# Semaphore threshold for preparing edge-network activations in the streamed GNN message kernel

A Trainium2 kernel in raw Bass, reviewed for correctness before it was run.

## The reference

~~~python
import numpy as np
import jax
import jax.numpy as jnp
def _softmax(x, axis=-1):
    return jax.nn.softmax(x, axis=axis)
def _gelu(x):
    return jax.nn.gelu(x, approximate=True)
def _silu(x):
    return jax.nn.silu(x)
def _sigmoid(x):
    return jax.nn.sigmoid(x)
def _layernorm(x, axis=-1, eps=1e-05):
    m = jnp.mean(x, axis=axis, keepdims=True)
    v = jnp.var(x, axis=axis, keepdims=True)
    return (x - m) / jnp.sqrt(v + eps)
def _scatter_add(tgt, idx, src, axis=0):
    return tgt.at[idx].add(src)
def _segment_sum(src, seg, n):
    return jax.ops.segment_sum(src, seg, n)
kernel_name = 'mk_gnn_preln_d1_gnn_r32_d9c630'
def setup_inputs(seed: int=0):
    np.random.seed(seed)
    _w = jnp.asarray
    def _rec_inputs():
        import jax
        import jax.numpy as jnp
        _gk = jax.random.key(seed)
        x = -0.0003542 + 1 * jax.random.normal(jax.random.fold_in(_gk, 1), (500, 256), jnp.float32)
        _s = jax.random.randint(jax.random.fold_in(_gk, 2), (8000,), 0, 500, jnp.int32)
        _d = jax.random.randint(jax.random.fold_in(_gk, 3), (8000,), 0, 500, jnp.int32)
        _loop = jnp.arange(500, dtype=jnp.int32)
        src = jnp.concatenate([_s, _d, _loop])
        dst = jnp.concatenate([_d, _s, _loop])
        _o = jnp.argsort(dst, stable=True)
        src = src[_o]
        dst = dst[_o]
        edge_attr_128 = 4.82035e-05 + 0.999966 * jax.random.normal(jax.random.fold_in(_gk, 11), (16500, 128), jnp.float32)
        edge_weight = jax.random.uniform(jax.random.fold_in(_gk, 13), (16500,), jnp.float32, 0.0, 0.999951)
        return (x, src, dst, edge_attr_128, edge_weight)
    x, src, dst, edge_attr_128, edge_weight = _rec_inputs()
    def _L0_gnn_setup():
        import jax, jax.numpy as jnp
        import numpy as np
        BN_EPS = 1e-05
        def _bn(x, gamma, beta, mean, var):
            return (x - mean) / jnp.sqrt(var + BN_EPS) * gamma + beta
        key = jax.random.key(seed)
        ks = jax.random.split(key, 24)
        N, E = (500, 2000)
        D_IN, H, D_OUT, D_E, KH = (256, 64, 256, 128, 32)
        s = 0.05
        inp = {}
        inp['x'] = jax.random.normal(ks[0], (N, D_IN), jnp.float32)
        inp['edge_input'] = jax.random.normal(ks[1], (E, D_E), jnp.float32)
        inp['edge_list'] = jax.random.randint(ks[2], (E, 2), 0, N, jnp.int32)
        inp['edge_weight'] = jax.random.uniform(ks[3], (E,), jnp.float32)
        inp['w1'] = jax.random.normal(ks[4], (D_IN, H), jnp.float32) * s
        inp['b1'] = jax.random.normal(ks[5], (H,), jnp.float32) * s
        inp['kw1'] = jax.random.normal(ks[6], (D_E, KH), jnp.float32) * s
        inp['kb1'] = jax.random.normal(ks[7], (KH,), jnp.float32) * s
        inp['kw2'] = jax.random.normal(ks[8], (KH, (H + 1) * H), jnp.float32) * s
        inp['kb2'] = jax.random.normal(ks[9], ((H + 1) * H,), jnp.float32) * s
        inp['w2'] = jax.random.normal(ks[10], (H, D_OUT), jnp.float32) * s
        inp['b2'] = jax.random.normal(ks[11], (D_OUT,), jnp.float32) * s
        def bn_params(k, d):
            k1, k2, k3, k4 = jax.random.split(k, 4)
            g = 1.0 + jax.random.normal(k1, (d,), jnp.float32) * s
            b = jax.random.normal(k2, (d,), jnp.float32) * s
            m = jax.random.normal(k3, (d,), jnp.float32) * s
            v = 0.5 + jax.random.uniform(k4, (d,), jnp.float32)
            return (g, b, m, v)
        inp['g_in'], inp['be_in'], inp['m_in'], inp['v_in'] = bn_params(ks[12], D_IN)
        inp['g_msg'], inp['be_msg'], inp['m_msg'], inp['v_msg'] = bn_params(ks[13], H)
        inp['g_upd'], inp['be_upd'], inp['m_upd'], inp['v_upd'] = bn_params(ks[14], H)
        inp['g_out'], inp['be_out'], inp['m_out'], inp['v_out'] = bn_params(ks[15], D_OUT)
        return inp
    _L0_gnn_all = _L0_gnn_setup()
    _L0_gnn_in = {k: v for k, v in _L0_gnn_all.items() if k in ('w1', 'b1', 'kw1', 'kb1', 'kw2', 'kb2', 'w2', 'b2', 'g_in', 'be_in', 'm_in', 'v_in', 'g_msg', 'be_msg', 'm_msg', 'v_msg', 'g_upd', 'be_upd', 'm_upd', 'v_upd', 'g_out', 'be_out', 'm_out', 'v_out')}
    del _L0_gnn_all
    return {'x': x, 'src': src, 'dst': dst, 'edge_attr_128': edge_attr_128, 'edge_weight': edge_weight, 'L0_gnn_w1': _L0_gnn_in['w1'], 'L0_gnn_b1': _L0_gnn_in['b1'], 'L0_gnn_kw1': _L0_gnn_in['kw1'], 'L0_gnn_kb1': _L0_gnn_in['kb1'], 'L0_gnn_kw2': _L0_gnn_in['kw2'], 'L0_gnn_kb2': _L0_gnn_in['kb2'], 'L0_gnn_w2': _L0_gnn_in['w2'], 'L0_gnn_b2': _L0_gnn_in['b2'], 'L0_gnn_g_in': _L0_gnn_in['g_in'], 'L0_gnn_be_in': _L0_gnn_in['be_in'], 'L0_gnn_m_in': _L0_gnn_in['m_in'], 'L0_gnn_v_in': _L0_gnn_in['v_in'], 'L0_gnn_g_msg': _L0_gnn_in['g_msg'], 'L0_gnn_be_msg': _L0_gnn_in['be_msg'], 'L0_gnn_m_msg': _L0_gnn_in['m_msg'], 'L0_gnn_v_msg': _L0_gnn_in['v_msg'], 'L0_gnn_g_upd': _L0_gnn_in['g_upd'], 'L0_gnn_be_upd': _L0_gnn_in['be_upd'], 'L0_gnn_m_upd': _L0_gnn_in['m_upd'], 'L0_gnn_v_upd': _L0_gnn_in['v_upd'], 'L0_gnn_g_out': _L0_gnn_in['g_out'], 'L0_gnn_be_out': _L0_gnn_in['be_out'], 'L0_gnn_m_out': _L0_gnn_in['m_out'], 'L0_gnn_v_out': _L0_gnn_in['v_out']}
def reference(x, src, dst, edge_attr_128, edge_weight, L0_gnn_w1, L0_gnn_b1, L0_gnn_kw1, L0_gnn_kb1, L0_gnn_kw2, L0_gnn_kb2, L0_gnn_w2, L0_gnn_b2, L0_gnn_g_in, L0_gnn_be_in, L0_gnn_m_in, L0_gnn_v_in, L0_gnn_g_msg, L0_gnn_be_msg, L0_gnn_m_msg, L0_gnn_v_msg, L0_gnn_g_upd, L0_gnn_be_upd, L0_gnn_m_upd, L0_gnn_v_upd, L0_gnn_g_out, L0_gnn_be_out, L0_gnn_m_out, L0_gnn_v_out):
    import jax
    import jax.numpy as jnp
    def _L0_gnn_ref(x, edge_input, edge_list, edge_weight, w1, b1, kw1, kb1, kw2, kb2, w2, b2, g_in, be_in, m_in, v_in, g_msg, be_msg, m_msg, v_msg, g_upd, be_upd, m_upd, v_upd, g_out, be_out, m_out, v_out):
        import jax, jax.numpy as jnp
        import numpy as np
        BN_EPS = 1e-05
        def _bn(x, gamma, beta, mean, var):
            return (x - mean) / jnp.sqrt(var + BN_EPS) * gamma + beta
        N = x.shape[0]
        H = w1.shape[1]
        node_in = edge_list[:, 0]
        node_out = edge_list[:, 1]
        xn = _bn(x, g_in, be_in, m_in, v_in)
        layer_input = jax.nn.relu(xn)
        msg = layer_input[node_in] @ w1 + b1
        msg = jax.nn.relu(_bn(msg, g_msg, be_msg, m_msg, v_msg))
        kern = jax.nn.relu(edge_input @ kw1 + kb1) @ kw2 + kb2
        kern = kern.reshape(-1, H + 1, H)
        msg = jnp.einsum('ejk,ek->ej', kern[:, 1:, :], msg) + kern[:, 0, :]
        update = jax.ops.segment_sum(msg * edge_weight[:, None], node_out, num_segments=N)
        update = jax.nn.relu(_bn(update, g_upd, be_upd, m_upd, v_upd))
        out = update @ w2 + b2
        out = _bn(out, g_out, be_out, m_out, v_out)
        return out
    edge_index_t = jnp.stack([src, dst], axis=1)
    h = jnp.maximum(_layernorm(x, axis=-1), 0.0)
    x = x + _L0_gnn_ref(h, edge_attr_128, edge_index_t, edge_weight, L0_gnn_w1, L0_gnn_b1, L0_gnn_kw1, L0_gnn_kb1, L0_gnn_kw2, L0_gnn_kb2, L0_gnn_w2, L0_gnn_b2, L0_gnn_g_in, L0_gnn_be_in, L0_gnn_m_in, L0_gnn_v_in, L0_gnn_g_msg, L0_gnn_be_msg, L0_gnn_m_msg, L0_gnn_v_msg, L0_gnn_g_upd, L0_gnn_be_upd, L0_gnn_m_upd, L0_gnn_v_upd, L0_gnn_g_out, L0_gnn_be_out, L0_gnn_m_out, L0_gnn_v_out)
    return x
_drawn_inputs = setup_inputs
def setup_inputs(seed=0):
    import zlib
    import numpy as np
    out = dict(_drawn_inputs(seed))
    spreads = {}
    factors = {'L0_gnn_be_upd': 5.506, 'L0_gnn_m_upd': 5.249}
    for name, (base, spread) in spreads.items():
        noise = np.random.default_rng([zlib.crc32(name.encode()), seed]).standard_normal(out[name].shape)
        drawn = base * np.exp(spread * noise) if base else spread * noise
        out[name] = jnp.asarray(drawn.astype(out[name].dtype))
    for name, factor in factors.items():
        out[name] = (out[name] * factor).astype(out[name].dtype)
    return out
~~~

## The kernel before

This version deadlocked:

~~~text
DeadlockException: Deadlock detected!
simulate(): machine quiescent with 5 timeline(s) still parked — deadlock:
  core 0 I-1024: parked on SemWait { wait: SyncWait { sync_type: semaphore, id: 155, ant_name: Some("back_done"), wait_mode: sem_ge_imm, wait_value: Some(65), wait_reg: None }, receive_overhead_ns: 4 }
  core 0 I-116: parked on SemWait { wait: SyncWait { sync_type: semaphore, id: 165, ant_name: Some("out_ready"), wait_mode: sem_ge_imm, wait_value: Some(2), wait_reg: None }, receive_overhead_ns: 0 }
  core 0 I-2595: parked on SemWait { wait: SyncWait { sync_type: semaphore, id: 150, ant_name: Some("r_ready"), wait_mode: sem_ge_imm, wait_value: Some(33), wait_reg: None }, receive_overhead_ns: 11 }
  core 0 I-374: parked on SemWait { wait: SyncWait { sync_type: semaphore, id: 149, ant_name: Some("edge_taken"), wait_mode: sem_ge_imm, wait_value: Some(34), wait_reg: None }, receive_overhead_ns: 8 }
  core 0 I-4697: parked on SemWait { wait: SyncWait { sync_type: semaphore, id: 154, ant_name: Some("rhs_ready"), wait_mode: sem_ge_imm, wait_value: Some(33), wait_reg: None }, receive_overhead_ns: 12 }
  The program has branches, so an instruction said to be still to come may never run.
  Core 0: PL is stuck at I-374 (EventSemaphore, just before kernel.py:227): edge_taken (Sem149) is 33 and must be >= 34. Everything found on this core that adds to it has run; DVE I-2095 (TensorTensor, kernel.py:397) is the last in program order.
[cut]
~~~

~~~python
import concourse.bass as bass
from concourse import mybir
from contextlib import ExitStack
N, D, E, H, KH, DE = 500, 256, 16500, 64, 32, 128
P = 128
TILES = -(-E // P)
QT = 4
HT = QT // 2
GQ = 4
GT = QT * GQ
GROUPS = TILES // GT
assert TILES == GROUPS * GT + 1
FQUADS = GROUPS * GQ
QUADS = FQUADS + 1
PAIRS = 2 * FQUADS + 1
HALVES = 4
WIN = 2 * HALVES
C1 = KH + 1
RW = HALVES * C1
TW = RW + 2 * HALVES
CA = C1 + 2
AW = N // 2 + HALVES - 1
NC, NP = 4, N // 4
SWEEPS = -(-N // WIN)
EARLY = 2
LEAD = 3
BN_EPS = LN_EPS = 1e-5
MID = (WIN - 1) / 2
def gnn_kernel(nc, x, src_row, src_col, dst, tile_dst, w, ea_t, w1, kw1, kmat, kmat0, w2, cols, rows, const, out):
    fp32, bf16, fp16, i32, u32 = (mybir.dt.float32, mybir.dt.bfloat16, mybir.dt.float16, mybir.dt.int32,
                                  mybir.dt.uint32)
    ALU = mybir.AluOpType
    ACT = mybir.ActivationFunctionType
    AX = mybir.AxisListType
    ds = bass.ds
    table = nc.dram_tensor("m_table", (2 * N, P), fp32).ap()
    with ExitStack() as ctx:
        def sb(name, shape, dt=fp32):
            return ctx.enter_context(nc.sbuf_tensor(name, shape, dt))
        def pb(name, shape, dt=fp32):
            return ctx.enter_context(nc.psum_tensor(name, shape, dt))
        def sem(name):
            return ctx.enter_context(nc.semaphore(name))
        xs = sb("xs", [NP, 2, 2, D])
        srcb = sb("srcb", [P, FQUADS * HT * P], fp16)
        srce = sb("srce", [P, TILES], i32)
        dste = sb("dste", [P, TILES], i32)
        tile_i = sb("tile_i", [P, TILES], i32)
        we = sb("we", [P, TILES])
        ea = sb("ea", [P, LEAD + 1, GT * P])
        ea_last = sb("ea_last", [P, P])
        w1s = sb("w1s", [P, 2, H])
        kw1s = sb("kw1s", [P, KH])
        kbd = sb("kbd", [P, CA, P])
        w2s = sb("w2s", [P, D])
        colp = sb("colp", [P, 17])
        rowp = sb("rowp", [P, 5, D])
        kb1b = sb("kb1b", [P, KH])
        kb1n = sb("kb1n", [P, KH])
        cst = sb("cst", [P, P + 1])
        ident, pcol = cst[:, 0:P], cst[:, P:P + 1]
        var = sb("var", [P, 4])
        sd = sb("sd", [P, 4])
        rs = sb("rs", [P, 4])
        nt = sb("nt", [P, 4])
        scl = sb("scl", [P, 4])
        bia = sb("bia", [P, 4])
        varo = sb("varo", [P, D])
        sdo = sb("sdo", [P, D])
        rso = sb("rso", [P, D])
        nto = sb("nto", [P, D])
        w2e = sb("w2e", [P, D])
        xb = sb("xb", [NP, 2, 2, D])
        st = sb("st", [NP, NC, 6])
        mv = sb("mv", [NP, NC, 2])
        lv = sb("lv", [NP, NC])
        lsd = sb("lsd", [NP, NC])
        lrs = sb("lrs", [NP, NC])
        lnt = sb("lnt", [NP, NC])
        lnb = sb("lnb", [NP, NC])
        h = sb("h", [NP, NC, D])
        lit = sb("lit", [P, 2, N])
        mt = sb("mt", [H, N])
        m3 = sb("m3", [NP, NC, 3, H], bf16)
        mrem = sb("mrem", [NP, NC, H])
        mrem2 = sb("mrem2", [NP, NC, H])
        mtab = sb("mtab", [NP, NC, 2, P])
        nid = sb("nid", [P, NC])
        par_i = sb("par_i", [P, TILES], i32)
        tpar_i = sb("tpar_i", [P, TILES], i32)
        par = sb("par", [P, TILES, 2])
        src2 = sb("src2", [P, TILES], i32)
        base = sb("base", [P, TILES])
        half_f = sb("half_f", [1, TILES + 3])
        half_i = sb("half_i", [1, TILES + 3], i32)
        rel = sb("rel", [P, TILES])
        off = sb("off", [P, TILES])
        off2 = sb("off2", [P, TILES])
        worst = sb("worst", [P, 1])
        bad = sb("bad", [P, 1])
        ones = sb("ones", [P, 1])
        flag = sb("flag", [1, 1], i32)
        wsel = sb("wsel", [P, TILES, 2, HALVES])
        wa = sb("wa", [P, TILES, HALVES])
        rsb = sb("rsb", [P, TILES, KH])
        rq = sb("rq", [P, 2, QT, C1])
        oh = sb("oh", [NP, 2, NC, HT * P], bf16)
        sg = sb("sg", [P, GQ, HT, P])
        sm = sb("sm", [P, 2, HT, 2, H])
        gfix = sb("gfix", [P, GQ, HT], i32)
        rhs = sb("rhs", [P, 2, QT, C1, HALVES])
        prod = sb("prod", [P, GQ, HT, TW])
        am = sb("am", [P, CA, AW])
        updt = sb("updt", [P, N // 2])
        outs = sb("outs", [NP, 2, 2, D])
        pf = pb("pf", [P, 2, 512])
        pr = pb("pr", [P, 2, 512])
        pa = pb("pa", [P, 4, 512])
        ld = {k: sem("ld_" + k) for k in ("x", "src0", "src1", "srce", "dst", "tile", "w", "w1", "kw1", "k", "w2",
                                          "cols", "rows", "kb1", "cst", "ea_last")}
        ea_pre = [sem(f"ea_pre{i}") for i in range(LEAD)]
        ea_in = [sem(f"ea_in{i}") for i in range(GQ)]
        gathered = [sem(f"gathered{i}") for i in range(GQ)]
        dv = sem("dv")
        win_step = sem("win_step")
        cleared = sem("cleared")
        stats_ready = sem("stats_ready")
        roots_ready = sem("roots_ready")
        scales_ready = sem("scales_ready")
        h_ready = sem("h_ready")
        hT_ready = sem("hT_ready")
        li_ready = sem("li_ready")
        z_ready = sem("z_ready")
        mt_ready = sem("mt_ready")
        mT_ready = sem("mT_ready")
        m3_ready = sem("m3_ready")
        mtab_ready = sem("mtab_ready")
        table_sent = sem("table_sent")
        consts_ready = sem("consts_ready")
        bad_ready = sem("bad_ready")
        badsum_ready = sem("badsum_ready")
        flag_ready = sem("flag_ready")
        index_ready = sem("index_ready")
        index_fixed = sem("index_fixed")
        edge_done = sem("edge_done")
        edge_taken = sem("edge_taken")
        r_ready = sem("r_ready")
        onehot_ready = sem("onehot_ready")
        front_done = sem("front_done")
        sm_ready = sem("sm_ready")
        rhs_ready = sem("rhs_ready")
        back_done = sem("back_done")
        prod_ready = sem("prod_ready")
        added = sem("added")
        sweep_done = sem("sweep_done")
        a_final = sem("a_final")
        u_done = sem("u_done")
        updt_ready = sem("updt_ready")
        rows_ready = sem("rows_ready")
        w2e_ready = sem("w2e_ready")
        out_mm = sem("out_mm")
        out_ready = sem("out_ready")
        out_sent = sem("out_sent")
        block = ctx.enter_context(nc.Block())
        def sweeps(eng, sweep):
            sweep(0)
            eng.wait_ge(flag_ready, 1)
            missed = eng.value_load(flag[0:1, 0:1], min_val=0, max_val=P)
            with eng.If(missed > 0):
                with eng.Fori(1, SWEEPS + 1) as s:
                    eng.wait_ge(sweep_done, s)
                    sweep(s)
            eng.end_ifs()
        @block.sync
        def _(sp):
            sp.dma_start(xs[:], x.rearrange("(c p b) d -> p c b d", p=NP, b=2)).then_inc(ld["x"], 16)
            sp.dma_start(colp[:], cols).then_inc(ld["cols"], 16)
            sp.dma_start(cst[:], const).then_inc(ld["cst"], 16)
            sp.dma_start(kw1s[:], kw1).then_inc(ld["kw1"], 16)
            sp.dma_start(w1s[:], w1.rearrange("(a p) k -> p a k", p=P)).then_inc(ld["w1"], 16)
            for g in range(LEAD):
                sp.dma_start(ea[:, g, :], ea_t[:, g * GT * P:(g + 1) * GT * P]).then_inc(ea_pre[g], 16)
            sp.dma_start(ea_last[:], ea_t[:, (TILES - 1) * P:]).then_inc(ld["ea_last"], 16)
            def load_quad(g, q):
                col = g * (GT * P) + q * (QT * P)
                sp.dma_start(ea[:, LEAD, q * QT * P:(q + 1) * QT * P],
                             ea_t[:, ds(col, QT * P)]).then_inc(ea_in[q], 16)
            for q in range(GQ):
                load_quad(LEAD, q)
            sp.wait_ge(cleared, 2)
            for b in range(2):
                sp.dma_start(kbd[b * H:(b + 1) * H, 0:C1, b * H:(b + 1) * H], kmat).then_inc(ld["k"], 16)
                sp.dma_start(kbd[0:C1, C1 + b, b * H:(b + 1) * H], kmat0).then_inc(ld["k"], 16)
                sp.dma_start(w2s[b * H:(b + 1) * H, :], w2).then_inc(ld["w2"], 16)
            with sp.Fori(LEAD, GROUPS - 1) as g:
                for q in range(GQ):
                    sp.wait_ge(edge_done, g * GQ + (q + 2))
                    load_quad(g + 1, q)
            rows_of = out.rearrange("(c p b) d -> p c b d", p=NP, b=2)
            for c in range(2):
                sp.wait_ge(out_ready, 2 * c + 2)
                sp.dma_start(rows_of[:, c], outs[:, c]).then_inc(out_sent, 16)
            sp.wait_ge(out_sent, 32)
        @block.gpsimd
        def _(pool):
            half = LEAD * GQ * HT * P
            pool.dma_start(srcb[:, 0:half], src_row[:, 0:half].to_broadcast([P, half])).then_inc(ld["src0"], 16)
            pool.dma_start(srcb[:, half:],
                           src_row[:, half:].to_broadcast([P, FQUADS * HT * P - half])).then_inc(ld["src1"], 16)
            nc.gpsimd.memset(am[:], 0.0).then_inc(cleared, 1)
            nc.gpsimd.memset(kbd[:], 0.0).then_inc(cleared, 1)
            pool.wait_ge(consts_ready, 1)
            def sweep(s):
                q0, p0 = s * QUADS, s * PAIRS
                first_sweep = isinstance(s, int)
                def fix_indices(t0, qi, slot, tiles=HT, first=False):
                    if not first:
                        pool.wait_ge(back_done, p0 + 2 * (qi - 3) - 1)
                    nc.gpsimd.tensor_tensor(gfix[:, slot, 0:tiles], src2[:, ds(t0, tiles)], par_i[:, ds(t0, tiles)],
                                            ALU.add).then_inc(index_fixed, 1)
                def make_r(t0, qi, par, fixed, tiles=QT, first=False):
                    if first_sweep:
                        pool.wait_ge(edge_taken, qi + 2)
                    if not first:
                        pool.wait_ge(back_done, p0 + 2 * (qi - 1))
                    pool.wait_ge(index_fixed, q0 + fixed)
                    nc.gpsimd.tensor_tensor(rq[:, par, 0:tiles, 0:KH], rsb[:, ds(t0, tiles), :],
                                            kb1b[:].unsqueeze(1).to_broadcast([P, tiles, KH]),
                                            ALU.add).then_inc(r_ready, 1)
                def gather(slot, tiles=HT):
                    for t in range(tiles):
                        pool.indirect_dma_start(
                            out=sg[:, slot, t, :], out_offset=None, in_=table,
                            in_offset=bass.IndirectOffsetOnAxis(ap=gfix[:, slot, t:t + 1].bitcast(u32), axis=0)
                        ).then_inc(gathered[slot], 16)
                def group(g, first=False, last=False):
                    for q in range(GQ):
                        qi, t0 = g * GQ + q, g * GT + q * QT
                        slot, tiles = (q + 3) % GQ, HT
                        if last and q > 0:
                            tiles = 1 if q == 1 else 0
                        if tiles:
                            fix_indices(t0 + 3 * QT, qi + 3, slot, tiles, first and q == 0)
                        make_r(t0 + QT, qi + 1, (q + 1) % 2, qi + 4 if tiles else QUADS,
                               1 if last and q == GQ - 1 else QT, first and q == 0)
                        gather(slot, tiles)
                for q in range(GQ - 1):
                    fix_indices(q * QT, q, q, first=True)
                make_r(0, 0, 0, GQ - 1, first=True)
                if first_sweep:
                    pool.wait_ge(table_sent, 16)
                for q in range(GQ - 1):
                    gather(q)
                group(0, first=True)
                with pool.Fori(1, GROUPS - 1) as g:
                    group(g)
                group(GROUPS - 1, last=True)
            sweeps(pool, sweep)
        @block.scalar
        def _(act):
            act.dma_start(srce[:], src_col).then_inc(ld["srce"], 16)
            act.dma_start(dste[:], dst).then_inc(ld["dst"], 16)
            act.dma_start(tile_i[:], tile_dst.to_broadcast([P, TILES])).then_inc(ld["tile"], 16)
            act.dma_start(we[:], w).then_inc(ld["w"], 16)
            act.dma_start(kb1b[:], rows[:, 5 * D:].to_broadcast([P, KH])).then_inc(ld["kb1"], 16)
            act.dma_start(rowp[:].rearrange("p a d -> p (a d)"),
                          rows[:, 0:5 * D].to_broadcast([P, 5 * D])).then_inc(ld["rows"], 16)
            act.wait_ge(stats_ready, 1)
            nc.scalar.activation(lsd[:], lv[:], ACT.Sqrt)
            nc.scalar.activation(sd[:], var[:], ACT.Sqrt).then_inc(roots_ready, 1)
            act.wait_ge(scales_ready, 1)
            for c in range(NC):
                nc.scalar.activation(h[:, c, :], xs[:, c // 2, c % 2, :], ACT.Relu, scale=lrs[:, c:c + 1],
                                     bias=lnb[:, c:c + 1]).then_inc(h_ready, 1)
            act.wait_ge(scales_ready, 2)
            act.wait_ge(hT_ready, 1)
            for a in range(2):
                nc.scalar.activation(lit[:, a, :], pf[:, a, 0:N], ACT.Relu, scale=scl[:, a:a + 1],
                                     bias=bia[:, a:a + 1]).then_inc(li_ready, 1)
            act.wait_ge(z_ready, 1)
            nc.scalar.activation(mt[:], pa[0:H, 0, 0:N], ACT.Relu, scale=scl[0:H, 2:3],
                                 bias=bia[0:H, 2:3]).then_inc(mt_ready, 1)
            act.wait_ge(mtab_ready, 1)
            act.dma_start(table.rearrange("(c p b2 b) k -> p c (b2 b k)", c=2, b2=2, b=2),
                          mtab[:].rearrange("p (c b2) b k -> p c (b2 b k)", c=2)).then_inc(table_sent, 16)
            act.wait_ge(rows_ready, 1)
            nc.scalar.activation(sdo[:], varo[:], ACT.Sqrt).then_inc(roots_ready, 1)
            def sweep(s):
                f0, p0, t0 = s * FQUADS, s * PAIRS, s * TILES
                def place_messages(qi, tile, pq, first=False):
                    act.wait_ge(front_done, f0 + (qi + 1))
                    if not first:
                        act.wait_ge(back_done, p0 + 2 * (qi - 1))
                    for t in range(HT):
                        for b in range(2):
                            ins = nc.scalar.activation(sm[:, pq, t, b, :], pf[:, pq, t * H:(t + 1) * H], ACT.Copy,
                                                       scale=par[:, ds(tile + t, 1), b])
                    ins.then_inc(sm_ready, 1)
                def take_products(qi, q, h, tiles=HT, first=False):
                    act.wait_ge(back_done, p0 + 2 * qi + (h + 1))
                    if not first:
                        act.wait_ge(added, t0 + QT * (qi - 1))
                    slot = 2 * (q % 2) + h
                    nc.scalar.copy(prod[:, slot, 0:tiles, :].rearrange("p t n -> p (t n)"),
                                   pa[:, slot, 0:tiles * TW]).then_inc(prod_ready, 1)
                def group(g, first=False, last=False):
                    for q in range(GQ):
                        qi, tile = g * GQ + q, g * GT + q * QT
                        if not (last and q == GQ - 1):
                            place_messages(qi + 1, tile + QT + HT, (q + 1) % 2, first and q == 0)
                        for h in range(2):
                            take_products(qi, q, h, first=first and q < 2)
                place_messages(0, HT, 0, first=True)
                group(0, first=True)
                with act.Fori(1, GROUPS - 1) as g:
                    group(g)
                group(GROUPS - 1, last=True)
                take_products(FQUADS, GQ, 0, 1)
            act.wait_ge(index_ready, 1)
            sweeps(act, sweep)
            act.wait_ge(u_done, 1)
            nc.scalar.activation(updt[:], pr[:, 0, 0:N // 2], ACT.Relu, scale=scl[:, 3:4],
                                 bias=bia[:, 3:4]).then_inc(updt_ready, 1)
        @block.vector
        def _(dve):
            done = [0]
            def step(ins):
                done[0] += 1
                ins.then_inc(dv, 1)
                dve.wait_ge(dv, done[0])
            def inverse_root(r, s, v, t):
                step(nc.vector.reciprocal(r, s))
                step(nc.vector.tensor_tensor(t, r, r, ALU.mult))
                step(nc.vector.tensor_tensor(t, t, v, ALU.mult))
                step(nc.vector.tensor_scalar(t, t, -0.5, 1.5, ALU.mult, ALU.add))
                step(nc.vector.tensor_tensor(r, r, t, ALU.mult))
            dve.wait_ge(ld["x"], 16)
            for c in range(NC):
                ins = nc.vector.bn_stats(st[:, c, :], xs[:, c // 2, c % 2, :])
            step(ins)
            for c in range(NC):
                ins = nc.vector.bn_aggr(mv[:, c, :], st[:, c, :])
            step(ins)
            step(nc.vector.tensor_scalar_add(lv[:], mv[:, :, 1], LN_EPS))
            dve.wait_ge(ld["cols"], 16)
            nc.vector.tensor_scalar_add(var[:], colp[:, 12:16], BN_EPS).then_inc(stats_ready, 1)
            dve.wait_ge(roots_ready, 1)
            dve.wait_ge(stats_ready, 1)
            inverse_root(lrs[:], lsd[:], lv[:], lnt[:])
            step(nc.vector.tensor_tensor(lnb[:], mv[:, :, 0], lrs[:], ALU.mult))
            nc.vector.tensor_scalar_mul(lnb[:], lnb[:], -1.0).then_inc(scales_ready, 1)
            inverse_root(rs[:], sd[:], var[:], nt[:])
            step(nc.vector.tensor_tensor(scl[:], colp[:, 0:4], rs[:], ALU.mult))
            step(nc.vector.tensor_copy(nt[:], colp[:, 8:12]))
            step(nc.vector.tensor_tensor(nt[:, 2:3], colp[:, 10:11], colp[:, 16:17], ALU.subtract))
            step(nc.vector.tensor_tensor(nt[:], nt[:], scl[:], ALU.mult))
            nc.vector.tensor_tensor(bia[:], colp[:, 4:8], nt[:], ALU.subtract).then_inc(scales_ready, 1)
            dve.wait_ge(ld["cst"], 16)
            for c in range(NC):
                nc.vector.tensor_scalar(nid[:, c:c + 1], pcol, 2.0, float(2 * NP * (c // 2) + c % 2), ALU.mult, ALU.add)
            nc.vector.memset(ones[:], 1.0)
            nc.vector.memset(mtab[:], 0.0)
            nc.vector.memset(half_f[:], 0.0)
            nc.vector.memset(pa[:, 2:4, 0:HT * TW], 0.0)
            step(nc.vector.memset(rq[:, :, :, KH:C1], 1.0))
            for k in ("srce", "dst", "tile", "w"):
                dve.wait_ge(ld[k], 16)
            step(nc.vector.tensor_single_scalar(par_i[:], dste[:], 1, op=ALU.bitwise_and))
            step(nc.vector.tensor_copy(par[:, :, 1], par_i[:]))
            nc.vector.tensor_scalar(par[:, :, 0], par[:, :, 1], -1.0, 1.0, ALU.mult, ALU.add)
            nc.vector.tensor_scalar_mul(src2[:], srce[:], 2.0)
            step(nc.vector.tensor_single_scalar(tpar_i[:], tile_i[:], 1, op=ALU.bitwise_and))
            step(nc.vector.tensor_tensor(base[:], tile_i[:], tpar_i[:], ALU.subtract))
            step(nc.vector.tensor_scalar_mul(half_f[:, 0:TILES], base[0:1, :], 0.5))
            step(nc.vector.tensor_copy(half_i[:], half_f[:]))
            step(nc.vector.tensor_tensor(rel[:], dste[:], base[:], ALU.subtract))
            def slot_weights():
                for a in range(HALVES):
                    for b in range(2):
                        ins = nc.vector.scalar_tensor_tensor(out=wsel[:, :, b, a], in0=rel[:],
                                                             scalar=float(2 * a + b), in1=we[:],
                                                             op0=ALU.is_equal, op1=ALU.mult)
                return ins
            def half_weights():
                return nc.vector.tensor_tensor(wa[:], wsel[:, :, 0, :], wsel[:, :, 1, :], ALU.add)
            step(slot_weights())
            half_weights().then_inc(index_ready, 1)
            step(nc.vector.tensor_scalar_add(off[:], rel[:], -MID))
            step(nc.vector.tensor_tensor(off2[:], off[:], off[:], ALU.mult))
            step(nc.vector.reduce_max(worst[:], off2[:], AX.X))
            nc.vector.tensor_scalar(bad[:], worst[:], MID * MID + 0.5, None, ALU.is_gt).then_inc(bad_ready, 1)
            dve.wait_ge(ld["kb1"], 16)
            step(nc.vector.tensor_scalar_mul(kb1n[:], kb1b[:], -1.0))
            nc.vector.memset(lnt[:], 0.0).then_inc(consts_ready, 1)
            def take_edge_layer(t0, order, pq, tiles=QT):
                dve.wait_ge(edge_done, order + 1)
                nc.vector.tensor_tensor(
                    rsb[:, ds(t0, tiles), :], pr[:, pq, 0:tiles * KH].rearrange("p (t c) -> p t c", c=KH),
                    kb1n[:].unsqueeze(1).to_broadcast([P, tiles, KH]), ALU.max).then_inc(edge_taken, 1)
            for i in range(EARLY):
                take_edge_layer(i * QT, i, i % 2)
            dve.wait_ge(mT_ready, 1)
            mp = pa[0:NP, 1, 0:NC * H].rearrange("p (c k) -> p c k", k=H)
            nc.vector.tensor_copy(mtab[:, :, 0, 0:H], mp)
            nc.vector.tensor_copy(mtab[:, :, 1, H:P], mp).then_inc(mtab_ready, 1)
            step(nc.vector.tensor_copy(m3[:, :, 0, :], mp))
            step(nc.vector.tensor_tensor(mrem[:], mp, m3[:, :, 0, :], ALU.subtract))
            step(nc.vector.tensor_copy(m3[:, :, 1, :], mrem[:]))
            step(nc.vector.tensor_tensor(mrem2[:], mrem[:], m3[:, :, 1, :], ALU.subtract))
            nc.vector.tensor_copy(m3[:, :, 2, :], mrem2[:]).then_inc(m3_ready, 1)
            dve.wait_ge(badsum_ready, 1)
            step(nc.vector.tensor_copy(flag[:], pa[0:1, 0, 0:1]))
            nc.vector.memset(pa[:, 0:2, 0:HT * TW], 0.0).then_inc(flag_ready, 1)
            for i in range(EARLY, LEAD * GQ):
                take_edge_layer(i * QT, i, i % 2)
            take_edge_layer((TILES - 1), LEAD * GQ, (LEAD * GQ) % 2, 1)
            dve.wait_ge(ld["rows"], 16)
            nc.vector.tensor_scalar_add(varo[:], rowp[:, 3, :], BN_EPS).then_inc(rows_ready, 1)
            regs = [dve.alloc_register(f"half{t}") for t in range(QT)]
            dve.wait_ge(cleared, 1)
            def sweep(s):
                f0, q0, p0, a0 = s * FQUADS, s * QUADS, s * PAIRS, s * TILES
                first_sweep = isinstance(s, int)
                def one_hot(qi, pq, first=False):
                    if not first:
                        dve.wait_ge(front_done, f0 + (qi - 1))
                    for c in range(NC):
                        ins = nc.vector.tensor_scalar(oh[:, pq, c, :], srcb[0:NP, ds(qi * (HT * P), HT * P)],
                                                      nid[0:NP, c:c + 1], None, ALU.is_equal)
                    ins.then_inc(onehot_ready, 1)
                def outer(t0, qi, pq, tiles=QT, first=False):
                    dve.wait_ge(r_ready, q0 + (qi + 1))
                    if not first:
                        dve.wait_ge(back_done, p0 + 2 * (qi - 1))
                    nc.vector.tensor_tensor(
                        rhs[:, pq, 0:tiles], rq[:, pq, 0:tiles].unsqueeze(3).to_broadcast([P, tiles, C1, HALVES]),
                        wa[:, ds(t0, tiles), :].unsqueeze(2).to_broadcast([P, tiles, C1, HALVES]),
                        ALU.mult).then_inc(rhs_ready, 1)
                def add(t0, qi, q, tiles=QT, first=False):
                    dve.reg_load(regs[0:tiles], half_i[0:1, ds(t0, tiles)])
                    at = [dve.snap(r, min_val=0, max_val=AW - HALVES) for r in regs[0:tiles]]
                    for t in range(tiles):
                        if t % HT == 0:
                            dve.wait_ge(prod_ready, p0 + 2 * qi + (t // HT + 1))
                        if not (first and t == 0 and first_sweep):
                            dve.wait_ge(added, a0 + QT * qi + t)
                        win = am[:, :, ds(at[t], HALVES)]
                        got = prod[:, 2 * (q % 2) + t // HT, t % HT, :]
                        nc.vector.tensor_tensor(win, win, got.rearrange("p (c a) -> p c a", a=HALVES),
                                                ALU.add).then_inc(added, 1)
                def group(g, first=False, last=False, edge=False):
                    for q in range(GQ):
                        qi, t0 = g * GQ + q, g * GT + q * QT
                        outer(t0 + QT, qi + 1, (q + 1) % 2, 1 if last and q == GQ - 1 else QT, first and q == 0)
                        if first and q == 0 and first_sweep:
                            dve.wait_ge(ld["src1"], 16)
                        if not (last and q >= GQ - 2):
                            one_hot(qi + 2, q % 2)
                        if edge:
                            take_edge_layer(t0 + LEAD * GT, qi + (LEAD * GQ + 1), (q + 1) % 2)
                        add(t0, qi, q, first=first and q == 0)
                if first_sweep:
                    dve.wait_ge(ld["src0"], 16)
                one_hot(0, 0, first=True)
                one_hot(1, 1, first=True)
                outer(0, 0, 0, first=True)
                group(0, first=True, edge=first_sweep)
                if first_sweep:
                    with dve.Fori(1, GROUPS - LEAD) as g:
                        group(g, edge=True)
                    with dve.Fori(GROUPS - LEAD, GROUPS - 1) as g:
                        group(g)
                else:
                    with dve.Fori(1, GROUPS - 1) as g:
                        group(g)
                group(GROUPS - 1, last=True)
                add((TILES - 1), FQUADS, 0, 1)
                dve.wait_ge(added, a0 + TILES)
            sweep(0)
            nc.vector.memset(lnt[:], 0.0).then_inc(sweep_done, 1)
            dve.wait_ge(flag_ready, 1)
            missed = dve.value_load(flag[0:1, 0:1], min_val=0, max_val=P)
            with dve.If(missed > 0):
                nc.vector.memset(am[:], 0.0)
                nc.vector.memset(base[:], float(-WIN))
                nc.vector.memset(half_f[:], float(-HALVES)).then_inc(win_step, 1)
                with dve.Fori(1, SWEEPS + 1) as s:
                    dve.wait_ge(sweep_done, s)
                    dve.wait_ge(win_step, s * 4 - 3)
                    nc.vector.tensor_scalar_add(half_f[:], half_f[:], float(HALVES))
                    nc.vector.tensor_scalar_add(base[:], base[:], float(WIN)).then_inc(win_step, 1)
                    dve.wait_ge(win_step, s * 4 - 2)
                    nc.vector.tensor_copy(half_i[:], half_f[:])
                    nc.vector.tensor_tensor(rel[:], dste[:], base[:], ALU.subtract).then_inc(win_step, 1)
                    dve.wait_ge(win_step, s * 4 - 1)
                    slot_weights().then_inc(win_step, 1)
                    dve.wait_ge(win_step, s * 4)
                    half_weights().then_inc(win_step, 1)
                    dve.wait_ge(win_step, s * 4 + 1)
                    sweep(s)
                    nc.vector.memset(lnt[:], 0.0).then_inc(sweep_done, 1)
            dve.end_ifs()
            nc.vector.memset(lnt[:], 0.0).then_inc(a_final, 1)
            dve.wait_ge(roots_ready, 2)
            inverse_root(rso[:], sdo[:], varo[:], nto[:])
            step(nc.vector.tensor_tensor(rso[:], rso[:], rowp[:, 0, :], ALU.mult))
            dve.wait_ge(ld["w2"], 32)
            nc.vector.tensor_tensor(w2e[:], w2s[:], rso[:], ALU.mult).then_inc(w2e_ready, 1)
            step(nc.vector.tensor_tensor(nto[:], rowp[:, 4, :], rowp[:, 2, :], ALU.subtract))
            step(nc.vector.tensor_tensor(nto[:], nto[:], rso[:], ALU.mult))
            step(nc.vector.tensor_tensor(nto[:], nto[:], rowp[:, 1, :], ALU.add))
            for c in range(NC):
                ins = nc.vector.tensor_tensor(xb[:, c // 2, c % 2, :], xs[:, c // 2, c % 2, :], nto[0:NP, :], ALU.add)
            step(ins)
            for c in range(NC):
                dve.wait_ge(out_mm, c + 1)
                nc.vector.tensor_tensor(outs[:, c // 2, c % 2, :], xb[:, c // 2, c % 2, :],
                                        pa[0:NP, c, 0:D], ALU.add).then_inc(out_ready, 1)
        @block.tensor
        def _(pe):
            def edge_layer(order, ea_quad, pq, tiles=QT, first=False):
                if not first:
                    pe.wait_ge(edge_taken, order - 1)
                for t in range(tiles):
                    ins = nc.tensor.matmul(pr[:, pq, t * KH:(t + 1) * KH], ea_quad[:, t * P:(t + 1) * P], kw1s[:],
                                           start=True, stop=True)
                ins.then_inc(edge_done, 1)
            def early_edge_layer(i):
                if i % GQ == 0:
                    pe.wait_ge(ea_pre[i // GQ], 16)
                edge_layer(i, ea[:, i // GQ, (i % GQ) * QT * P:(i % GQ + 1) * QT * P], i % 2, first=i < 2)
            pe.wait_ge(ld["cst"], 16)
            for c in range(NC):
                pe.wait_ge(h_ready, c + 1)
                for a in range(2):
                    ins = nc.tensor.transpose(pf[:, a, c * NP:(c + 1) * NP], h[:, c, a * P:(a + 1) * P],
                                              ident[0:NP, 0:NP])
            ins.then_inc(hT_ready, 1)
            pe.wait_ge(ld["w1"], 16)
            for a in range(2):
                pe.wait_ge(li_ready, a + 1)
                ins = nc.tensor.matmul(pa[0:H, 0, 0:N], w1s[:, a, :], lit[:, a, :], start=a == 0, stop=a == 1)
            ins.then_inc(z_ready, 1)
            pe.wait_ge(ld["kw1"], 16)
            for i in range(EARLY):
                early_edge_layer(i)
            pe.wait_ge(mt_ready, 1)
            for c in range(NC):
                ins = nc.tensor.transpose(pa[0:NP, 1, c * H:(c + 1) * H], mt[:, c * NP:(c + 1) * NP],
                                          ident[0:H, 0:H])
            ins.then_inc(mT_ready, 1)
            pe.wait_ge(consts_ready, 1)
            pe.wait_ge(bad_ready, 1)
            nc.tensor.matmul(pa[0:1, 0, 0:1], bad[:], ones[:], start=True, stop=True).then_inc(badsum_ready, 1)
            for i in range(EARLY, LEAD * GQ):
                early_edge_layer(i)
            pe.wait_ge(ld["ea_last"], 16)
            edge_layer(LEAD * GQ, ea_last, (LEAD * GQ) % 2, 1)
            pe.wait_ge(m3_ready, 1)
            pe.wait_ge(flag_ready, 1)
            def sweep(s):
                f0, q0, p0 = s * FQUADS, s * QUADS, s * PAIRS
                first_sweep = isinstance(s, int)
                def front(qi, pq, first=False):
                    pe.wait_ge(onehot_ready, f0 + (qi + 1))
                    if not first:
                        pe.wait_ge(sm_ready, f0 + (qi - 1))
                    for t in range(HT):
                        for c in range(NC):
                            for part in range(3):
                                ins = nc.tensor.matmul(pf[:, pq, t * H:(t + 1) * H],
                                                       oh[:, pq, c, t * P:(t + 1) * P], m3[:, c, part, :],
                                                       start=c == 0 and part == 0, stop=c == NC - 1 and part == 2)
                    ins.then_inc(front_done, 1)
                def back(g, qi, q, tiles=QT, first=False):
                    pq, slot = q % 2, q % GQ
                    for t in range(tiles):
                        h = t // HT
                        if t == 0:
                            visits = (g + 1) * (16 * HT) if tiles == QT else GROUPS * 16 * HT + 16
                            pe.wait_ge(gathered[slot], s * (GROUPS * 16 * HT + 16 * (slot == 0)) + visits)
                            pe.wait_ge(rhs_ready, q0 + (qi + 1))
                        if t == HT:
                            pe.wait_ge(sm_ready, f0 + (qi + 1))
                        if t % HT == 0 and not first:
                            pe.wait_ge(prod_ready, p0 + 2 * qi + (h - 3))
                        bank = pa[:, 2 * pq + h, (t % HT) * TW:(t % HT + 1) * TW]
                        messages = sg[:, slot, t, :] if h == 0 else sm[:, pq, t - HT].rearrange("p b k -> p (b k)")
                        nc.tensor.matmul(bank[:, 0:RW], messages, rhs[:, pq, t].rearrange("p c a -> p (c a)"),
                                         start=True, stop=True)
                        ins = nc.tensor.matmul(bank[0:C1, RW:TW], rq[:, pq, t, :],
                                               wsel[:, ds(g * GT + (q * QT + t), 1), :, :]
                                               .rearrange("p t b a -> p (t b a)"), start=True, stop=True)
                        if t % HT == HT - 1 or t == tiles - 1:
                            ins.then_inc(back_done, 1)
                def group(g, first=False, last=False, edge=False):
                    for q in range(GQ):
                        qi = g * GQ + q
                        if not (last and q == GQ - 1):
                            front(qi + 1, (q + 1) % 2, first=first and q == 0)
                        if edge:
                            pe.wait_ge(ea_in[q], (g + 1) * 16)
                            edge_layer(qi + (LEAD * GQ + 1), ea[:, LEAD, q * QT * P:(q + 1) * QT * P], (q + 1) % 2)
                        back(g, qi, q, first=first and q < 2)
                front(0, 0, first=True)
                group(0, first=True, edge=first_sweep)
                if first_sweep:
                    with pe.Fori(1, GROUPS - LEAD) as g:
                        group(g, edge=True)
                    with pe.Fori(GROUPS - LEAD, GROUPS - 1) as g:
                        group(g)
                else:
                    with pe.Fori(1, GROUPS - 1) as g:
                        group(g)
                group(GROUPS - 1, last=True)
                back(GROUPS - 1, FQUADS, GQ, 1)
            sweeps(pe, sweep)
            pe.wait_ge(a_final, 1)
            pe.wait_ge(ld["k"], 64)
            for c in range(CA):
                rows_in = P if c < C1 else C1
                ins = nc.tensor.matmul(pr[:, 0, 0:N // 2], kbd[0:rows_in, c, :], am[0:rows_in, c, 0:N // 2],
                                       start=c == 0, stop=c == CA - 1)
            ins.then_inc(u_done, 1)
            pe.wait_ge(updt_ready, 1)
            pe.wait_ge(w2e_ready, 1)
            for c in range(2):
                for b in range(2):
                    nc.tensor.matmul(pa[0:NP, 2 * c + b, 0:D], updt[b * H:(b + 1) * H, c * NP:(c + 1) * NP],
                                     w2e[b * H:(b + 1) * H, :], start=True, stop=True).then_inc(out_mm, 1)
def kernel(x, src, dst, edge_attr_128, edge_weight, **params):
    import numpy as np
    import concourse.bacc as bacc
    from concourse import mybir as mb
    from concourse.bass_utils import run_bass_kernel_spmd
    p = {k[len("L0_gnn_"):]: np.asarray(v) for k, v in params.items()}
    src, dst, w = np.asarray(src), np.asarray(dst), np.asarray(edge_weight)
    pad = TILES * P - E
    src = np.concatenate([src, np.zeros(pad, src.dtype)])
    dst = np.concatenate([dst, np.repeat(dst[-1:], pad)])
    w = np.concatenate([w, np.zeros(pad, w.dtype)])
    kern = np.concatenate([p["kw2"], p["kb2"][None]]).reshape(C1, H + 1, H)
    wide = lambda v: np.concatenate([v, np.zeros(P - H, v.dtype)])
    twice = lambda v: np.concatenate([v, v])
    cols = [c for k in ("g", "be", "m", "v") for c in
            (p[k + "_in"][:P], p[k + "_in"][P:], wide(p[k + "_msg"]), twice(p[k + "_upd"]))] + [wide(p["b1"])]
    rows = [p[k + "_out"] for k in ("g", "be", "m", "v")] + [p["b2"], p["kb1"]]
    arrays = {
        "x": np.asarray(x),
        "src_row": src[:FQUADS * QT * P].reshape(FQUADS, 2, HT * P)[:, 1].reshape(1, -1),
        "src_col": src.reshape(TILES, P).T,
        "dst": dst.reshape(TILES, P).T,
        "tile_dst": dst[None, ::P],
        "w": w.reshape(TILES, P).T,
        "ea_t": np.concatenate([np.asarray(edge_attr_128), np.zeros((pad, DE), np.float32)]).T,
        "w1": p["w1"], "kw1": p["kw1"],
        "kmat": kern[:, 1:, :].transpose(2, 0, 1), "kmat0": kern[:, 0, :], "w2": p["w2"],
        "cols": np.stack(cols, axis=1), "rows": np.concatenate(rows)[None, :],
        "const": np.concatenate([np.eye(P), np.arange(P)[:, None]], axis=1).astype(np.float32),
    }
    arrays = {"in_" + k: np.ascontiguousarray(v) for k, v in arrays.items()}
    nc = bacc.Bacc("TRN2", target_bir_lowering=False, num_devices=1)
    args = [nc.dram_tensor(k, v.shape, mb.dt.from_np(v.dtype), kind="ExternalInput").ap() for k, v in arrays.items()]
    args.append(nc.dram_tensor("out_x", (N, D), mb.dt.float32, kind="ExternalOutput").ap())
    gnn_kernel(nc, *args)
    r = run_bass_kernel_spmd(nc, [arrays], core_ids=[0])
    return r.results[0]["out_x"]
~~~

## The change

The kernel streams 129 edge tiles through five engines: 32 full quads of four tiles and one final single-tile quad. The edge-network layer for that single tile is computed early, out of quad order, so its place in the `edge_taken` count does not follow the formula used for full quads. The change gives the single-tile call of `make_r` its own threshold, the total number of edge-layer evacuations, and keeps `qi + 2` for every full quad.

~~~diff
--- before.py
+++ after.py
@@ -219,9 +219,9 @@
                     nc.gpsimd.tensor_tensor(gfix[:, slot, 0:tiles], src2[:, ds(t0, tiles)], par_i[:, ds(t0, tiles)],
                                             ALU.add).then_inc(index_fixed, 1)
                 def make_r(t0, qi, par, fixed, tiles=QT, first=False):
                     if first_sweep:
-                        pool.wait_ge(edge_taken, qi + 2)
+                        pool.wait_ge(edge_taken, QUADS if tiles == 1 else qi + 2)
                     if not first:
                         pool.wait_ge(back_done, p0 + 2 * (qi - 1))
                     pool.wait_ge(index_fixed, q0 + fixed)
                     nc.gpsimd.tensor_tensor(rq[:, par, 0:tiles, 0:KH], rsb[:, ds(t0, tiles), :],
~~~

## The check

The check is the build for the chip, then a run in the instruction-level simulator with its race detector on. The run must end, and the outputs must be finite and agree with the reference within bounds. The ways it can end:

A. it passes
B. a data race: two accesses to the same memory (SBUF, PSUM or DRAM) that nothing orders, a PSUM bank conflict among them
C. a semaphore race: a wait that different increments can meet, or an increment or clear that is not ordered with a wait and can change what the wait sees
D. deadlock or hang: instructions wait on each other for ever, whether the build finds the cycle, the simulator stops, or the run times out
E. NaN or inf turns up in an output or on the way
F. wrong values: finite, but they differ from the reference by more than the check allows
G. a read of memory that was never written or still holds another tile's data, or an access out of bounds
H. the build refuses the kernel: no space, an operand or instruction that the hardware rules do not allow, or a check of the builder such as low-precision accumulation
I. the chip stops the program with an error

## The review, before the run

**Constants.** TILES=129, GROUPS=8, FQUADS=32, QUADS=33, PAIRS=65.

**The changed wait.** Only DVE increments `edge_taken`. It adds 2 in the EARLY loop, 10 up to order 11, 1 for the last tile (order 12), and 5 groups × 4 = 20 in the first sweep, which is 33 in all.
- Quads 0..11 have order qi and need qi+1; `qi + 2` is enough.
- Quads 12..31 have order qi+1 and need exactly qi+2; the largest is 33.
- Quad 32 is order 12, so 13 would be enough. The old threshold of 34 could never be met.
- `tiles == 1` in `make_r` occurs only for `last and q == GQ - 1`. The new wait is 33, and DVE reaches 33 without needing that quad. No cycle.

**Rest of quad 32.**
- `index_fixed`: 3 + 28 + 1 + 1 = 33, and the wait is QUADS.
- `back_done` 62 comes from quads 0..30. It protects `rq` and `rhs` parity 0, last used by quad 30.
- `r_ready`: 1 + 32 = 33, which meets `outer`. `rhs_ready` then reaches 33 for PE.
- `gathered[0]`: 32 first, 7 × 32 from the groups, then 16, giving 272 = `GROUPS * 16 * HT + 16`. The other slots end at 256.
- `back` waits `prod_ready` 61, which is quad 30's first half in bank 0. Its one increment takes `back_done` to 65.
- `take_products(FQUADS, GQ, 0, 1)` waits for 65 and `added` 124, and uses slot 0. `add` waits `prod_ready` 65, then `added` 128, and ends at 129.

**Edge stream.** Reloading `ea[:, LEAD, q]` in SP trip g waits `edge_done` g·4+q+2. At g=3 that is q+14, just past order q+13, which read the slot. `ea_in[q]` gets five loads for five consuming groups. `pr` banks alternate, and PE's `edge_taken >= order - 1` covers the evacuation two orders back. Load columns and `rsb` tile offsets agree (tile 48+4q at g=0).

**Buffers in rotation.**
- `sg` and `gfix`: `back_done` 2·qi−7 is exactly the first half of quad qi−4.
- `sm`, `oh`, `pf`, `prod` and the `pa` banks all wait for the user two quads earlier.
- `am`: each add waits for the previous one.

**PSUM.** In the sweep, every group in a `pa` bank is a single start-and-stop matmul, so clearing written bits harms no open accumulation. Rows above 33 in columns 132..139 hold the memset zeros, so `take_products` reads defined data. `pf` accumulates one 12-matmul group at a time.

**After the sweep.** With about 33 edges per node, 128 sorted edges fit the 8-node window, so `flag` should be 0 and the extra sweeps are skipped. PE waits `a_final` and `ld["k"]` 64 before reading `am` and `kbd`. `pr` bank 0 is free by then. ACT waits `u_done`. The output matmuls use four banks, and DVE reads bank c only after `out_mm` c+1. SP sends each half at `out_ready` 2 and 4, then waits for both DMAs.

**Values.** `table` row 2·src+parity matches `mtab`. `kmat` as [k, c, j] matches the einsum. `kmat0` meets columns 33 and 34 through `(b a)`. The three-part bf16 split keeps about fp32 precision. The batch-norm folds and the (c p b) output layout match the reference. Padding edges have weight 0.

**Least trusted place.** It is the tail, which the earlier run never reached. There the memset of `lnt` for `sweep_done` and the one for `a_final` write the same bytes on DVE with no wait on the first. Both are in-order writes of the same value that nothing reads. The Trainium skill's VectorE page warns of stale same-engine reads after writes; there is no such read here. Every real read-after-write in the tail goes through `step` or a semaphore.

The earlier run had four engines parked at the last quad, so the long pipeline had executed without another complaint.

A 88%, B 4%, C 2%, D 2%, E 0.5%, F 2%, G 0.5%, H 0.5%, I 0.5%
Forecast: A

## The result

The version failed with a data race.

~~~text
RaceCondition: Single-core race (core 0)
WRITE(lnt) without proper synchronization with prior op WRITE(lnt) which is DVE instruction #394, but this WRITE is only synchronized with DVE instructions through #393.
Prior Instruction I-2643 : DVE Memset wait:S[added]>=129 out=[dt.float32@lnt_set:[[4, 125], [1, 4]]] mode=Const constant=0  update:S[sweep_done]++1
Current Instruction I-3539 : DVE Memset out=[dt.float32@lnt_set:[[4, 125], [1, 4]]] mode=Const constant=0  update:S[a_final]++1
~~~

## The repair

A later version passed the same check. Against the failing version:

~~~diff
--- before.py
+++ after.py
@@ -153,7 +153,6 @@
         prod_ready = sem("prod_ready")
         added = sem("added")
         sweep_done = sem("sweep_done")
-        a_final = sem("a_final")
         u_done = sem("u_done")
         updt_ready = sem("updt_ready")
         rows_ready = sem("rows_ready")
@@ -170,6 +169,7 @@
                 with eng.Fori(1, SWEEPS + 1) as s:
                     eng.wait_ge(sweep_done, s)
                     sweep(s)
+                eng.wait_ge(sweep_done, SWEEPS + 1)
             eng.end_ifs()
         @block.sync
         def _(sp):
@@ -391,7 +391,7 @@
             nc.vector.tensor_scalar(bad[:], worst[:], MID * MID + 0.5, None, ALU.is_gt).then_inc(bad_ready, 1)
             dve.wait_ge(ld["kb1"], 16)
             step(nc.vector.tensor_scalar_mul(kb1n[:], kb1b[:], -1.0))
-            nc.vector.memset(lnt[:], 0.0).then_inc(consts_ready, 1)
+            dve.sem_inc(consts_ready, 1)
             def take_edge_layer(t0, order, pq, tiles=QT):
                 dve.wait_ge(edge_done, order + 1)
                 nc.vector.tensor_tensor(
@@ -477,7 +477,7 @@
                 add((TILES - 1), FQUADS, 0, 1)
                 dve.wait_ge(added, a0 + TILES)
             sweep(0)
-            nc.vector.memset(lnt[:], 0.0).then_inc(sweep_done, 1)
+            dve.sem_inc(sweep_done, 1)
             dve.wait_ge(flag_ready, 1)
             missed = dve.value_load(flag[0:1, 0:1], min_val=0, max_val=P)
             with dve.If(missed > 0):
@@ -498,9 +498,8 @@
                     half_weights().then_inc(win_step, 1)
                     dve.wait_ge(win_step, s * 4 + 1)
                     sweep(s)
-                    nc.vector.memset(lnt[:], 0.0).then_inc(sweep_done, 1)
+                    dve.sem_inc(sweep_done, 1)
             dve.end_ifs()
-            nc.vector.memset(lnt[:], 0.0).then_inc(a_final, 1)
             dve.wait_ge(roots_ready, 2)
             inverse_root(rso[:], sdo[:], varo[:], nto[:])
             step(nc.vector.tensor_tensor(rso[:], rso[:], rowp[:, 0, :], ALU.mult))
@@ -615,7 +614,7 @@
                 group(GROUPS - 1, last=True)
                 back(GROUPS - 1, FQUADS, GQ, 1)
             sweeps(pe, sweep)
-            pe.wait_ge(a_final, 1)
+            pe.wait_ge(sweep_done, 1)
             pe.wait_ge(ld["k"], 64)
             for c in range(CA):
                 rows_in = P if c < C1 else C1
~~~

## Which parts matter

Each of these was run through the same check:

- only the part of the repair at lines 173 to 173 (from `eng.end_ifs()`) of the failing version: failed with a data race, as before
- only the part of the repair at lines 394 to 394 (from `nc.vector.memset(lnt[:], 0.0).then_inc(consts_ready, 1)`) of the failing version: failed with a data race, as before
- only the part of the repair at lines 480 to 480 (from `nc.vector.memset(lnt[:], 0.0).then_inc(sweep_done, 1)`) of the failing version: passed the check
- only the part of the repair at lines 501 to 503 (from `nc.vector.memset(lnt[:], 0.0).then_inc(sweep_done, 1)`) of the failing version: deadlocked ("DeadlockException: Deadlock detected! / simulate(): machine quiescent with 10 timeline(s) still parked — deadlock: /   core 0 I-116: parked on SemWait { wait: SyncWait { sync_type: semaphore, id: 165, ant_name: Some("out_ready"), wait_mode: sem_ge_imm, wait_value: Some(2), wait_reg: None }, receive_overhead_ns: 0 }")
- only the part of the repair at lines 618 to 618 (from `pe.wait_ge(a_final, 1)`) of the failing version: failed with a data race, as before

## Why

The race is between two writes to `lnt` on the Vector engine, both used only to carry a semaphore increment. In code order they are:

1. after `sweep(0)`: `nc.vector.memset(lnt[:], 0.0).then_inc(sweep_done, 1)`
2. after `dve.end_ifs()`: `nc.vector.memset(lnt[:], 0.0).then_inc(a_final, 1)`

The first starts after `dve.wait_ge(added, a0 + TILES)`, which the tool prints as `S[added]>=129`. That wait proves the adds are complete, the last engine instruction before the memset. This fits "only synchronized with DVE instructions through #393", with the memset itself as #394.

Between the two memsets the Vector engine executes one unconditional wait, `dve.wait_ge(flag_ready, 1)`. Its increment comes from the earlier `nc.vector.memset(pa[:, 0:2, 0:HT * TW], 0.0)`, so it says nothing about #394. The wait that would cover #394 is `dve.wait_ge(sweep_done, s)` at `s` = 1, but it lies inside `with dve.If(missed > 0):`. Had that branch run, the second memset would have been ordered after #394. The message says it was not, so the branch was skipped. `dve.wait_ge(roots_ready, 2)` comes only after the second memset.

The changed threshold is not the cause, and it did its work. The run reached an instruction that waits for 129 adds, which includes the last single-tile quad. The two memsets stood in the earlier version too. That run parked before the first of them, so the race was hidden behind the deadlock.

**What removes it.** The run of line 480 alone passed. It replaces the first memset by `dve.sem_inc(sweep_done, 1)`, so the first write no longer exists. This is a cure and not a silencing: the memset carried no data. The increment still follows the wait for all 129 adds, so `sweep_done` keeps its meaning.

**What does not, taken alone.**
- Lines 173, 394 and 618 each failed with the same race, since both memsets stay.
- Lines 501 to 503 delete the second memset and with it the only increment of `a_final`. PE's `pe.wait_ge(a_final, 1)` stands after its sweeps and before the matmuls that feed `u_done`. ACT waits for `u_done`, DVE waits later for `out_mm`, and SP waits for `out_ready`. That run deadlocked.

In the full repair, 501 to 503, 618 and 173 belong together. `a_final` goes away, PE waits on `sweep_done`, and the engines in the extra-sweep branch wait for `SWEEPS + 1` = 64, which is 1 + 63 increments. The change at 394 has nothing to do with this race. The removed declaration of `a_final` was not run alone.

**Not settled.** With line 480 alone, the branch path still has the loop's last `lnt` memset followed by the `a_final` memset with no wait between. The shown message implies the branch was skipped, so that pair was not exercised. The full repair removes it. A `dve.wait_ge(sweep_done, 1)` before the second memset should also order the reported pair; not run.

## On a chip

Probably only the checker objects: both memsets write 0.0 to the same bytes, and no code reads `lnt` after the early `inverse_root`, so either landing order leaves the same contents. Each increment still follows the wait for the adds. This rests on the code; no chip run is shown.

## The review in hindsight

The review found the exact pair and called it the least trusted place: the two `lnt` memsets "write the same bytes on DVE with no wait on the first". It then let the pair go with "Both are in-order writes of the same value that nothing reads", gave B 4% and forecast A.

The step that went wrong was judging harm where the check asks for order. It assumed, without a line to support it, that program order on one engine orders two writes, or that equal values excuse them. The check's own definition is two accesses to the same memory that nothing orders, and the run shows that it counts two same-engine writes with no wait between them.

The code hinted at the stricter rule before any run. `step` follows each increment of `dv` with `dve.wait_ge(dv, done[0])`, on the same engine. Each `add` waits on `added` from the one before. The extra-sweep loop waits on `sweep_done` before its own `lnt` memset. On the path that skips the branch no such wait stands between the two memsets, and on the branch path none stands between the loop's last `lnt` memset and the `a_final` one.

The closing argument, that the long pipeline had already run without complaint, could not cover this pair. The review itself says the tail had never been reached.

Its arithmetic for the changed threshold and the last quad's counts was right as far as the run shows: the quad completed.

## What to carry to other kernels

When a change clears a deadlock, review the code after the old stopping point as if it were new, because the deadlocked run has not checked it. A dummy write that only carries a semaphore increment is still a write to the race detector, so two of them on the Vector engine to one scratch buffer need a completion wait or an explicit drain between, even with equal values. Follow the path on which a conditional block is skipped, since a wait inside that block orders nothing there. If the preceding wait already proves the work complete, a bare semaphore increment can replace the dummy write, as the passing full repair shows.
